# Ordering of the residual-stream buffers on the Vector engine in a seven-stage, hand-synchronised layer pipeline

A Trainium2 kernel in raw Bass, reviewed for correctness before it was run.

## The reference

~~~python
import numpy as np
import jax
import jax.numpy as jnp
def _softmax(x, axis=-1):
    return jax.nn.softmax(x, axis=axis)
def _gelu(x):
    return jax.nn.gelu(x, approximate=True)
def _silu(x):
    return jax.nn.silu(x)
def _sigmoid(x):
    return jax.nn.sigmoid(x)
def _layernorm(x, axis=-1, eps=1e-05):
    m = jnp.mean(x, axis=axis, keepdims=True)
    v = jnp.var(x, axis=axis, keepdims=True)
    return (x - m) / jnp.sqrt(v + eps)
def _scatter_add(tgt, idx, src, axis=0):
    return tgt.at[idx].add(src)
def _segment_sum(src, seg, n):
    return jax.ops.segment_sum(src, seg, n)
kernel_name = 'mk_flamingo_gated_d2_seqx_r8_3041c0'
def setup_inputs(seed: int=0):
    np.random.seed(seed)
    _w = jnp.asarray
    def _rec_inputs():
        import jax
        import jax.numpy as jnp
        _rk = jax.random.key(seed)
        x = 0.0002417 + 0.9998 * jax.random.normal(jax.random.fold_in(_rk, 1), (32, 128, 128), jnp.float32)
        _lenS = 128 - jax.random.randint(jax.random.fold_in(_rk, 7), (32,), 0, max(1, 128 // 4) + 1, jnp.int32)
        _lenS2 = 128 - jax.random.randint(jax.random.fold_in(_rk, 8), (32,), 0, max(1, 128 // 4) + 1, jnp.int32)
        _ctx_1024P = jax.random.normal(jax.random.fold_in(_rk, 11), (32, 16, 128), jnp.float32)
        _ctx_1024c = jax.random.dirichlet(jax.random.fold_in(_rk, 511), 0.3 * jnp.ones((16,), jnp.float32), (32, 128))
        _ctx_1024t = jnp.einsum('bsk,bkd->bsd', _ctx_1024c, _ctx_1024P)
        _ctx_1024t = _ctx_1024t * jax.lax.rsqrt(jnp.mean(jnp.square(_ctx_1024t)) + 1e-12) * 0.953939
        ctx_1024 = 7.22013e-05 + 1.00017 * (_ctx_1024t + 0.3 * jax.random.normal(jax.random.fold_in(_rk, 611), (32, 128, 128), jnp.float32))
        _validS = jnp.arange(128)[None, :] < _lenS[:, None]
        _validS2 = jnp.arange(128)[None, :] < _lenS2[:, None]
        _causal = jnp.tril(jnp.ones((128, 128), dtype=bool))
        mask_BxS2_bk0 = jnp.logical_not(jnp.broadcast_to(_validS2[:, :], (32, 128)))
        _g = jax.random.normal(jax.random.fold_in(_rk, 9001), (2, 2), jnp.float32)
        _g = jnp.sign(_g) * jnp.maximum(jnp.abs(_g), 1.0) + (_g == 0) * 1.0
        g_xattn = _g[0]
        g_ffn = _g[1]
        return (x, ctx_1024, mask_BxS2_bk0, g_xattn, g_ffn)
    x, ctx_1024, mask_BxS2_bk0, g_xattn, g_ffn = _rec_inputs()
    def _L0_xattn_setup():
        import jax, jax.numpy as jnp
        import numpy as np
        EMB = 128
        HEADS = 16
        HEAD_DIM = EMB // HEADS
        key = jax.random.key(seed)
        ks = jax.random.split(key, 12)
        B, S = (4, 256)
        scale = 1.0 / np.sqrt(EMB)
        inp = {'values': jax.random.normal(ks[0], (B, S, EMB), jnp.float32), 'keys': jax.random.normal(ks[1], (B, S, EMB), jnp.float32), 'query': jax.random.normal(ks[2], (B, S, EMB), jnp.float32), 'Wv': jax.random.normal(ks[3], (EMB, EMB), jnp.float32) * scale, 'bv': jnp.zeros((EMB,), jnp.float32), 'Wk': jax.random.normal(ks[4], (EMB, EMB), jnp.float32) * scale, 'bk': jnp.zeros((EMB,), jnp.float32), 'Wq': jax.random.normal(ks[5], (EMB, EMB), jnp.float32) * scale, 'bq': jnp.zeros((EMB,), jnp.float32), 'Wo': jax.random.normal(ks[6], (EMB, EMB), jnp.float32) * scale, 'bo': jnp.zeros((EMB,), jnp.float32)}
        return inp
    _L0_xattn_all = _L0_xattn_setup()
    _L0_xattn_in = {k: v for k, v in _L0_xattn_all.items() if k in ('Wv', 'bv', 'Wk', 'bk', 'Wq', 'bq', 'Wo', 'bo')}
    del _L0_xattn_all
    def _L0_ffn_setup():
        import jax, jax.numpy as jnp
        import numpy as np
        B, C, D, O = (4, 512, 128, 128)
        PROJ = 32
        RANKS = [1, 2, 4, 8]
        E = len(RANKS)
        CLAMP_MAX = float(np.log(1.0 / 0.01))
        def _l2norm(v, axis):
            return v / jnp.maximum(jnp.linalg.norm(v, axis=axis, keepdims=True), 1e-12)
        key = jax.random.key(seed)
        ks = jax.random.split(key, 16)
        inp = {'x': jax.random.normal(ks[0], (B, C, D), dtype=jnp.float32), 'W': jax.random.normal(ks[1], (O, D), dtype=jnp.float32) / np.sqrt(D), 'Wp': jax.random.normal(ks[2], (PROJ, D), dtype=jnp.float32) / np.sqrt(D), 'bp': jnp.zeros((PROJ,), dtype=jnp.float32), 'sim': jax.random.normal(ks[3], (PROJ, E), dtype=jnp.float32) * 0.01, 'temp': jnp.full((1,), np.log(1.0 / 0.5), dtype=jnp.float32)}
        for i, r in enumerate(RANKS):
            inp[f'Wd{i}'] = jax.random.normal(ks[4 + 2 * i], (r, D), dtype=jnp.float32) / r
            inp[f'Wu{i}'] = jax.random.normal(ks[5 + 2 * i], (O, r), dtype=jnp.float32) * 0.01
        return inp
    _L0_ffn_all = _L0_ffn_setup()
    _L0_ffn_in = {k: v for k, v in _L0_ffn_all.items() if k in ('W', 'Wp', 'bp', 'sim', 'temp', 'Wd0', 'Wu0', 'Wd1', 'Wu1', 'Wd2', 'Wu2', 'Wd3', 'Wu3')}
    del _L0_ffn_all
    def _L1_xattn_setup():
        import jax, jax.numpy as jnp
        import numpy as np
        DIM = 128
        HEADS = 8
        DIM_HEAD = 64
        INNER = HEADS * DIM_HEAD
        LN_EPS = 1e-05
        def _layernorm(x, g, b):
            mu = jnp.mean(x, axis=-1, keepdims=True)
            var = jnp.var(x, axis=-1, keepdims=True)
            return (x - mu) * jax.lax.rsqrt(var + LN_EPS) * g + b
        key = jax.random.key(seed)
        ks = jax.random.split(key, 8)
        b, n, m = (4, 256, 64)
        x = jax.random.normal(ks[0], (b, n, DIM), dtype=jnp.float32)
        media = jax.random.normal(ks[1], (b, m, DIM), dtype=jnp.float32)
        media_mask = jax.random.randint(ks[2], (b, m), 0, 2).astype(jnp.bool_)
        media_mask = media_mask.at[:, 0].set(True)
        ln_g = jnp.ones((DIM,), jnp.float32)
        ln_b = jnp.zeros((DIM,), jnp.float32)
        s = 0.02
        Wq = jax.random.normal(ks[3], (DIM, INNER), jnp.float32) * s
        Wkv = jax.random.normal(ks[4], (DIM, 2 * INNER), jnp.float32) * s
        Wo = jax.random.normal(ks[5], (INNER, DIM), jnp.float32) * s
        return {'x': x, 'media': media, 'media_mask': media_mask, 'ln_g': ln_g, 'ln_b': ln_b, 'Wq': Wq, 'Wkv': Wkv, 'Wo': Wo}
    _L1_xattn_all = _L1_xattn_setup()
    _L1_xattn_in = {k: v for k, v in _L1_xattn_all.items() if k in ('ln_g', 'ln_b', 'Wq', 'Wkv', 'Wo')}
    del _L1_xattn_all
    def _L1_ffn_setup():
        import jax, jax.numpy as jnp
        import numpy as np
        E = 8
        K = 2
        CAPACITY_FACTOR = 1.25
        key = jax.random.key(seed)
        ks = jax.random.split(key, 4)
        B, T, C, H = (8, 256, 128, 512)
        x = jax.random.normal(ks[0], (B, T, C), jnp.float32)
        Wr = jax.random.normal(ks[1], (C, E), jnp.float32) * 0.02
        br = jnp.zeros((E,), jnp.float32)
        W1 = jax.random.normal(ks[2], (E, C, H), jnp.float32) * 0.02
        b1 = jnp.zeros((E, H), jnp.float32)
        W2 = jax.random.normal(ks[3], (E, H, C), jnp.float32) * 0.02
        b2 = jnp.zeros((E, C), jnp.float32)
        return {'x': x, 'Wr': Wr, 'br': br, 'W1': W1, 'b1': b1, 'W2': W2, 'b2': b2}
    _L1_ffn_all = _L1_ffn_setup()
    _L1_ffn_in = {k: v for k, v in _L1_ffn_all.items() if k in ('Wr', 'br', 'W1', 'b1', 'W2', 'b2')}
    del _L1_ffn_all
    return {'x': x, 'ctx_1024': ctx_1024, 'mask_BxS2_bk0': mask_BxS2_bk0, 'g_xattn': g_xattn, 'g_ffn': g_ffn, 'L0_xattn_Wv': _L0_xattn_in['Wv'], 'L0_xattn_bv': _L0_xattn_in['bv'], 'L0_xattn_Wk': _L0_xattn_in['Wk'], 'L0_xattn_bk': _L0_xattn_in['bk'], 'L0_xattn_Wq': _L0_xattn_in['Wq'], 'L0_xattn_bq': _L0_xattn_in['bq'], 'L0_xattn_Wo': _L0_xattn_in['Wo'], 'L0_xattn_bo': _L0_xattn_in['bo'], 'L0_ffn_W': _L0_ffn_in['W'], 'L0_ffn_Wp': _L0_ffn_in['Wp'], 'L0_ffn_bp': _L0_ffn_in['bp'], 'L0_ffn_sim': _L0_ffn_in['sim'], 'L0_ffn_temp': _L0_ffn_in['temp'], 'L0_ffn_Wd0': _L0_ffn_in['Wd0'], 'L0_ffn_Wu0': _L0_ffn_in['Wu0'], 'L0_ffn_Wd1': _L0_ffn_in['Wd1'], 'L0_ffn_Wu1': _L0_ffn_in['Wu1'], 'L0_ffn_Wd2': _L0_ffn_in['Wd2'], 'L0_ffn_Wu2': _L0_ffn_in['Wu2'], 'L0_ffn_Wd3': _L0_ffn_in['Wd3'], 'L0_ffn_Wu3': _L0_ffn_in['Wu3'], 'L1_xattn_ln_g': _L1_xattn_in['ln_g'], 'L1_xattn_ln_b': _L1_xattn_in['ln_b'], 'L1_xattn_Wq': _L1_xattn_in['Wq'], 'L1_xattn_Wkv': _L1_xattn_in['Wkv'], 'L1_xattn_Wo': _L1_xattn_in['Wo'], 'L1_ffn_Wr': _L1_ffn_in['Wr'], 'L1_ffn_br': _L1_ffn_in['br'], 'L1_ffn_W1': _L1_ffn_in['W1'], 'L1_ffn_b1': _L1_ffn_in['b1'], 'L1_ffn_W2': _L1_ffn_in['W2'], 'L1_ffn_b2': _L1_ffn_in['b2']}
def reference(x, ctx_1024, mask_BxS2_bk0, g_xattn, g_ffn, L0_xattn_Wv, L0_xattn_bv, L0_xattn_Wk, L0_xattn_bk, L0_xattn_Wq, L0_xattn_bq, L0_xattn_Wo, L0_xattn_bo, L0_ffn_W, L0_ffn_Wp, L0_ffn_bp, L0_ffn_sim, L0_ffn_temp, L0_ffn_Wd0, L0_ffn_Wu0, L0_ffn_Wd1, L0_ffn_Wu1, L0_ffn_Wd2, L0_ffn_Wu2, L0_ffn_Wd3, L0_ffn_Wu3, L1_xattn_ln_g, L1_xattn_ln_b, L1_xattn_Wq, L1_xattn_Wkv, L1_xattn_Wo, L1_ffn_Wr, L1_ffn_br, L1_ffn_W1, L1_ffn_b1, L1_ffn_W2, L1_ffn_b2):
    import jax
    import jax.numpy as jnp
    def _L0_xattn_ref(values, keys, query, Wv, bv, Wk, bk, Wq, bq, Wo, bo):
        import jax, jax.numpy as jnp
        import numpy as np
        EMB = 128
        HEADS = 16
        HEAD_DIM = EMB // HEADS
        B, S, _ = values.shape
        v = values @ Wv.T + bv
        k = keys @ Wk.T + bk
        q = query @ Wq.T + bq
        v = v.reshape(B, S, HEADS, HEAD_DIM)
        k = k.reshape(B, S, HEADS, HEAD_DIM)
        q = q.reshape(B, S, HEADS, HEAD_DIM)
        scores = jnp.einsum('bshd,bsgd->bshg', q, k) * HEAD_DIM ** (-0.5)
        attn = jax.nn.softmax(scores, axis=-1)
        out = jnp.einsum('bshg,bsgd->bshd', attn, v)
        out = out.reshape(B, S, EMB)
        return out @ Wo.T + bo
    def _L0_ffn_ref(x, W, Wp, bp, sim, temp, Wd0, Wu0, Wd1, Wu1, Wd2, Wu2, Wd3, Wu3):
        import jax, jax.numpy as jnp
        import numpy as np
        B, C, D, O = (4, 512, 128, 128)
        PROJ = 32
        RANKS = [1, 2, 4, 8]
        E = len(RANKS)
        CLAMP_MAX = float(np.log(1.0 / 0.01))
        def _l2norm(v, axis):
            return v / jnp.maximum(jnp.linalg.norm(v, axis=axis, keepdims=True), 1e-12)
        base = jnp.einsum('bcd,od->bco', x, W)
        xf = x.reshape(-1, x.shape[-1])
        proj = _l2norm(xf @ Wp.T + bp, axis=1)
        simn = _l2norm(sim, axis=0)
        scale = jnp.exp(jnp.minimum(temp, CLAMP_MAX))
        logits = proj @ simn * scale
        lw = jax.nn.softmax(logits, axis=1)
        top1 = jnp.argmax(lw, axis=1)
        ret = jnp.where(jnp.arange(E)[None, :] == top1[:, None], lw, 0.0)
        ret = ret.reshape(x.shape[0], x.shape[1], E)
        downs = (Wd0, Wd1, Wd2, Wd3)
        ups = (Wu0, Wu1, Wu2, Wu3)
        l = jnp.stack([jnp.einsum('bcr,or->bco', jnp.einsum('bcd,rd->bcr', x, d), u) for d, u in zip(downs, ups)], axis=2)
        res = jnp.sum(ret[..., None] * l, axis=2)
        return base + res
    def _L1_xattn_ref(x, media, media_mask, ln_g, ln_b, Wq, Wkv, Wo):
        import jax, jax.numpy as jnp
        import numpy as np
        DIM = 128
        HEADS = 8
        DIM_HEAD = 64
        INNER = HEADS * DIM_HEAD
        LN_EPS = 1e-05
        def _layernorm(x, g, b):
            mu = jnp.mean(x, axis=-1, keepdims=True)
            var = jnp.var(x, axis=-1, keepdims=True)
            return (x - mu) * jax.lax.rsqrt(var + LN_EPS) * g + b
        scale = DIM_HEAD ** (-0.5)
        xn = _layernorm(x, ln_g, ln_b)
        q = xn @ Wq
        kv = media @ Wkv
        k, v = jnp.split(kv, 2, axis=-1)
        def split_heads(t):
            b_, s_, _ = t.shape
            return t.reshape(b_, s_, HEADS, DIM_HEAD).transpose(0, 2, 1, 3)
        q, k, v = (split_heads(q) * scale, split_heads(k), split_heads(v))
        sim = jnp.einsum('bhid,bhjd->bhij', q, k)
        neg_inf = jnp.finfo(sim.dtype).min
        sim = jnp.where(media_mask[:, None, None, :], sim, neg_inf)
        attn = jax.nn.softmax(sim, axis=-1)
        out = jnp.einsum('bhij,bhjd->bhid', attn, v)
        out = out.transpose(0, 2, 1, 3).reshape(x.shape[0], x.shape[1], INNER)
        return out @ Wo
    def _L1_ffn_ref(x, Wr, br, W1, b1, W2, b2):
        import jax, jax.numpy as jnp
        import numpy as np
        E = 8
        K = 2
        CAPACITY_FACTOR = 1.25
        B, T, C = x.shape
        cap = max(1, int(T / E * CAPACITY_FACTOR))
        probs = jax.nn.softmax(x @ Wr + br, axis=-1)
        topk_p, topk_e = jax.lax.top_k(probs, K)
        e_flat = topk_e.reshape(B, T * K)
        p_flat = topk_p.reshape(B, T * K)
        oh = jax.nn.one_hot(e_flat, E, dtype=jnp.int32)
        pos_all = jnp.cumsum(oh, axis=1) - oh
        pos = jnp.take_along_axis(pos_all, e_flat[:, :, None], axis=2)[:, :, 0]
        keep = pos < cap
        b_idx = jnp.arange(B)[:, None]
        flat_idx = (e_flat * B + b_idx) * cap + jnp.minimum(pos, cap - 1)
        x_rep = jnp.broadcast_to(x[:, :, None, :], (B, T, K, C)).reshape(B, T * K, C)
        buf = jnp.zeros((E * B * cap, C), x.dtype).at[flat_idx.reshape(-1)].add((x_rep * keep[:, :, None].astype(x.dtype)).reshape(-1, C))
        buf = buf.reshape(E, B * cap, C)
        h = jax.nn.relu(jnp.einsum('enc,ech->enh', buf, W1) + b1[:, None, :])
        y = jnp.einsum('enh,ehc->enc', h, W2) + b2[:, None, :]
        y_tok = y.reshape(E * B * cap, C)[flat_idx.reshape(-1)].reshape(B, T * K, C)
        y_tok = y_tok * (p_flat * keep.astype(x.dtype))[:, :, None]
        return y_tok.reshape(B, T, K, C).sum(axis=2)
    x = x + jnp.tanh(g_xattn[0]) * _L0_xattn_ref(ctx_1024, ctx_1024, _layernorm(x, axis=-1), L0_xattn_Wv, L0_xattn_bv, L0_xattn_Wk, L0_xattn_bk, L0_xattn_Wq, L0_xattn_bq, L0_xattn_Wo, L0_xattn_bo)
    x = x + jnp.tanh(g_ffn[0]) * _L0_ffn_ref(_layernorm(x, axis=-1), L0_ffn_W, L0_ffn_Wp, L0_ffn_bp, L0_ffn_sim, L0_ffn_temp, L0_ffn_Wd0, L0_ffn_Wu0, L0_ffn_Wd1, L0_ffn_Wu1, L0_ffn_Wd2, L0_ffn_Wu2, L0_ffn_Wd3, L0_ffn_Wu3)
    x = x + jnp.tanh(g_xattn[1]) * _L1_xattn_ref(_layernorm(x, axis=-1), ctx_1024, mask_BxS2_bk0, L1_xattn_ln_g, L1_xattn_ln_b, L1_xattn_Wq, L1_xattn_Wkv, L1_xattn_Wo)
    x = x + jnp.tanh(g_ffn[1]) * _L1_ffn_ref(_layernorm(x, axis=-1), L1_ffn_Wr, L1_ffn_br, L1_ffn_W1, L1_ffn_b1, L1_ffn_W2, L1_ffn_b2)
    return x
_drawn_inputs = setup_inputs
def setup_inputs(seed=0):
    import zlib
    import numpy as np
    out = dict(_drawn_inputs(seed))
    spreads = {'g_ffn': (-1.0, 0.6),
     'L0_xattn_bv': (0.0, 0.278),
     'L0_xattn_bk': (0.0, 0.359),
     'L0_xattn_bq': (0.0, 0.31),
     'L0_xattn_bo': (0.0, 0.1),
     'L0_ffn_bp': (0.0, 0.8),
     'L1_xattn_ln_g': (1.0, 0.6),
     'L1_xattn_ln_b': (0.0, 0.8),
     'L1_ffn_br': (0.0, 0.727),
     'L1_ffn_b1': (0.0, 0.8),
     'L1_ffn_b2': (0.0, 0.693)}
    factors = {'L0_ffn_Wp': 3.634,
     'L0_ffn_sim': 3.455,
     'L0_ffn_Wd0': 4.061,
     'L0_ffn_Wu0': 3.759,
     'L0_ffn_Wd1': 6.974,
     'L0_ffn_Wu1': 6.934,
     'L0_ffn_Wd2': 8.0,
     'L0_ffn_Wu2': 8.0,
     'L0_ffn_Wd3': 8.0,
     'L0_ffn_Wu3': 8.0,
     'L1_xattn_Wq': 8.0,
     'L1_ffn_Wr': 4.44,
     'L1_ffn_W1': 8.0,
     'L1_ffn_W2': 6.425}
    for name, (base, spread) in spreads.items():
        noise = np.random.default_rng([zlib.crc32(name.encode()), seed]).standard_normal(out[name].shape)
        drawn = base * np.exp(spread * noise) if base else spread * noise
        out[name] = jnp.asarray(drawn.astype(out[name].dtype))
    for name, factor in factors.items():
        out[name] = (out[name] * factor).astype(out[name].dtype)
    return out
~~~

## The kernel before

This version failed with a data race:

~~~text
RaceCondition: Single-core race (core 0)
WRITE(x2) without proper synchronization with prior op READ(x2) which is DVE instruction #1793, but this WRITE is only synchronized with DVE instructions through #1791.
Prior Instruction I-3800 : DVE TensorTensor wait:S[y1_mm]>=29 out=[dt.float32@x3_set+3584:[[4096, 128], [1, 128]]] in=[dt.float32@x2_set:[[256, 128], [1, 128]], dt.float32@psX_set:[[512, 128], [1, 128]]] op=AluOpType.add  update:S[x3_ready]++1
Current Instruction I-3802 : DVE TensorTensor wait:S[res0_mm]>=31 out=[dt.float32@x2_set:[[256, 128], [1, 128]]] in=[dt.float32@x1b_set:[[256, 128], [1, 128]], dt.float32@psB_set+384:[[512, 128], [1, 128]]] op=AluOpType.add  update:S[x2_ready]++1
~~~

Parts that the change does not touch are left out, as marked.

~~~python
from contextlib import ExitStack
import concourse.bass as bass
from concourse import mybir
ALU = mybir.AluOpType
ACT = mybir.ActivationFunctionType
F32 = mybir.dt.float32
BF16 = mybir.dt.bfloat16
U8 = mybir.dt.uint8
U32 = mybir.dt.uint32
X = mybir.AxisListType.X
ds = bass.ds
P = 128
B = 32
H0, D0 = 16, 8
H1, D1 = 8, 64
RANKS = (1, 2, 4, 8)
NR = sum(RANKS)
PROJ = 32
E = 8
HID = 512
HC = HID // P
CAP = 20
ES = E * CAP
HALF = ES // 2
MASKED = -float(2.0 ** 100)
CLAMP = 4.605170185988092
A1, A2, B1, B2, C1, C2, DD = range(7)
STAGES = 7
STEPS = B + STAGES - 1
LN_STAGES = (A1, B1, C1, DD)
def build(nc, a, out):
    ctx = ExitStack()
    with ctx:
        def sb(name, shape, dt=F32):
            return ctx.enter_context(nc.sbuf_tensor(name, shape, dt))
        def bank(name):
            return ctx.enter_context(nc.psum_tensor(name, [P, 512], F32))
        def sem(name):
            return ctx.enter_context(nc.semaphore(name))
# ... lines 40 to 180 left out
        names = ("xb_ready qkv_mm qkv_ready qk_prod s0_ready mx0_ready s0m_ready e0_ready sum0_ready rs0_ready av_prod "
# ... lines 182 to 185 left out
                 "m2_ready mr2_ready msplit_ready m_turned mT_ready "
                 "sT_mm0 sT_mm1 p_ready0 p_ready1 pv_mm rs1_ready o1_ready o1_turned o1T_ready y1_mm x3_ready "
                 "router_mm lgD_ready top_ready idx_ready idxf_ready first_ready chosen_ready chosenb_ready dlD_ready "
                 "exD_ready rsD_ready gD_ready gate_ready pos_mm slot_ready disp_ready comb_ready disp_mm comb_turned "
                 "bufT_ready combT_ready").split()
        S = {n: sem(n) for n in names}
        N_CONST = 34
# ... lines 193 to 233 left out
        E_LOOP = E // 2
        HB = B * CAP // 2
# ... lines 236 to 478 left out
        def _(pe):
# ... lines 480 to 490 left out
            def step(i, par, t):
# ... lines 492 to 507 left out
                step_done(pe, ln_xn, t)
                done(pe, S["x3_ready"], t - 1 - C2)
                for n in range(lo, hi):
                    last = nc.tensor.transpose(psX[:, n * P:(n + 1) * P], xn[:, n, :], ident[:, :])
# ... lines 512 to 659 left out
        def _(dve):
            tt, ts = nc.vector.tensor_tensor, nc.vector.tensor_scalar
            dve.wait_ge(s_const, 16 * N_CONST)
            dve.wait_ge(s_setup_pe, 1)
            ts(simrn[:, :], psB[0:PROJ, 0:NR], 1e-24, None, ALU.max).then_inc(s_setup_dve, 1)
            ts(temp[:, :], temp[:, :], CLAMP, None, ALU.min).then_inc(s_setup_dve, 1)
            dve.wait_ge(s_setup_pool, 7)
            dve.wait_ge(s_setup_act, 1)
            nc.vector.scalar_tensor_tensor(sim15[:, :], simrn[:, :], tscale[:, 0:1], sim15[:, :], ALU.mult, ALU.mult)
            nc.vector.tensor_copy(bpwide[:, :], bpcol[:, 0:1].broadcast_to([PROJ, P])).then_inc(s_setup_dve, 1)
            dve.wait_ge(s_tanh, 1)
            ts(wo0[:, :], wo0[:, :], tg[:, 0:1], None, ALU.mult)
            ts(bo0[:, :], bo0[:, :], tg[:, 0:1], None, ALU.mult)
            ts(wffn0[:, 0:P], wffn0[:, 0:P], tg[:, 2:3], None, ALU.mult)
            ts(wu0[:, :], wu0[:, :], tg[0:NR, 2:3], None, ALU.mult)
            ts(wo1[:, :, :], wo1[:, :, :], tg[:, 1:2], None, ALU.mult)
            nc.vector.memset(bffn0[:, PROJ + NR:], 0.0).then_inc(s_setup_dve, 1)
            dve.wait_ge(s_setup_pe, 2)
            nc.vector.tensor_copy(wffn0[:, P + PROJ:P + PROJ + NR], psQ[:, 0:NR]).then_inc(s_setup_dve, 1)
            dve.wait_ge(s_setup_pe, 3)
            nc.vector.tensor_copy(bffn0[:, PROJ:PROJ + NR], psX[:, 0:NR]).then_inc(s_setup_dve, 1)
            dve.wait_ge(s_setup_pe, 4)
            ts(bq1[:, :], psD[:, 0:4], float(D1) ** -0.5, None, ALU.mult).then_inc(s_setup_dve, 1)
            ts(wq1[:, :], wq1[:, :], ln_g[:, 0:1], float(D1) ** -0.5, ALU.mult, ALU.mult).then_inc(s_setup_dve, 1)
            nc.vector.memset(first[:, :], 0.0).then_inc(s_setup_dve, 1)
            def step(i, par, t):
                lo, hi = ln_slots(t)
                if live(t, A1):
                    loaded(dve, x_loaded, i, par, A1)
                if live(t, B1):
                    done(dve, S["x1_ready"], t - B1)
                if live(t, C1):
                    done(dve, S["x2_ready"], t - C1)
                if live(t, DD):
                    done(dve, S["x3_ready"], t - DD)
                for n in range(lo, hi):
                    last = nc.vector.bn_stats(stats[:, n, :], ln_input(n, i, par))
                last.then_inc(ln_stats, 1)
                dve.wait_ge(ln_stats, t + 1)
                step_done(dve, ln_v1, t - 1)
                if live(t, B2):
                    k, p = t - B2, (par - B2) % 2
                    done(dve, S["ss_ready"], k)
                    done(dve, S["rn_ready"], k - 1)
                    ts(ssm[:, :], ss[:, p:p + 1], 1e-24, None, ALU.max).then_inc(S["ssm_ready"], 1)
                for n in range(lo, hi):
                    last = nc.vector.bn_aggr(mv[:, n, :], stats[:, n, :])
                last.then_inc(ln_mv, 1)
                if live(t, A2):
                    k, p = t - A2, (par - A2) % 2
                    done(dve, S["qkv_ready"], k)
                    pqk = prod_qk[:, :].rearrange("p (h g d) -> p h g d", h=H0, g=H0)
                    qv = bc(qkv[:, p, 0:P].rearrange("p (h d) -> p h d", h=H0), 2, H0)
                    kv = bc(qkv[:, p, P:2 * P].rearrange("p (g d) -> p g d", g=H0), 1, H0)
                    tt(pqk, qv, kv, ALU.mult).then_inc(S["qk_prod"], 1)
                step_done(dve, ln_rstd, t)
                dve.wait_ge(ln_mv, t + 1)
                step_done(dve, ln_turned, t - 1)
                done(dve, S["disp_mm"], t - 1 - DD)
                for n in range(lo, hi):
                    last = ts(xn[:, n, :], ln_input(n, i, par), mv[:, n, 0:1], rstd[:, n:n + 1], ALU.subtract, ALU.mult)
                last.then_inc(ln_xn, 1)
                if live(t, A2):
                    k = t - A2
                    done(dve, S["qk_prod"], k)
                    nc.vector.reduce_sum(s0[:, :], prod_qk[:, :].rearrange("p (s d) -> p s d", d=D0), X).then_inc(S["s0_ready"], 1)
                    done(dve, S["s0_ready"], k)
                    s3 = s0[:, :].rearrange("p (h g) -> p h g", h=H0)
                    nc.vector.reduce_max(mx0[:, :], s3, X).then_inc(S["mx0_ready"], 1)
                    done(dve, S["mx0_ready"], k)
                    done(dve, S["e0_ready"], k - 1)
                    tt(s0m[:, :].rearrange("p (h g) -> p h g", h=H0), s3, bc(mx0[:, :], 2, H0),
                       ALU.subtract).then_inc(S["s0m_ready"], 1)
                if live(t, C2):
                    k = t - C2
                    done(dve, S["pv_mm"], k)
                    done(dve, S["o1_turned"], k - 1)
                    kv2 = [kb[:, 0:4 * (D1 + 1)].rearrange("p (h d) -> p h d", h=4) for kb in (K2, K3)]
                    for n in range(2):
                        last = nc.vector.reciprocal(rs1[:, 4 * n:4 * n + 4], kv2[n][:, :, D1])
                    last.then_inc(S["rs1_ready"], 1)
                    done(dve, S["rs1_ready"], k)
                    for n in range(2):
                        last = tt(o1[:, 4 * n:4 * n + 4, :], kv2[n][:, :, 0:D1], bc(rs1[:, 4 * n:4 * n + 4], 2, D1), ALU.mult)
                    last.then_inc(S["o1_ready"], 1)
                if live(t, A1):
                    done(dve, S["qkv_mm"], t)
                    done(dve, S["av_prod"], t - 2)
                    tt(qkv[:, par, :], psQ[:, 0:3 * P], bqkv0[:, :], ALU.add).then_inc(S["qkv_ready"], 1)
                if live(t, B1):
                    k, p = t - B1, (par - B1) % 2
                    done(dve, S["ffn0_mm"], k)
                    done(dve, S["ss_ready"], k - 2)
                    tt(pj[:, p, :], psB[:, P:P + PROJ + 2 * NR], bffn0[:, :], ALU.add).then_inc(S["pj_ready"], 1)
                if live(t, C1):
                    k, p = t - C1, (par - C1) % 2
                    dve.wait_ge(mask_loaded[p], 32 * (i + (par - C1) // 2 + 1))
                    done(dve, S["p_ready1"], k - 2)
                    ts(mcol[:, p:p + 1], mcol8[:, p:p + 1], -MASKED, MASKED, ALU.mult, ALU.add).then_inc(S["mcol_ready"], 1)
                    done(dve, S["s1_mm"], k - 2)
                    ts(mrow[:, p, :], mrow8[:, p, :], -MASKED, MASKED, ALU.mult, ALU.add).then_inc(S["mrow_ready"], 1)
                if live(t, DD):
                    k = t - DD
                    done(dve, S["router_mm"], k)
                    tt(lgD[:, :], psD[:, 0:E], br[:, :], ALU.add).then_inc(S["lgD_ready"], 1)
                    done(dve, S["lgD_ready"], k)
                if live(t, B1):
                    k, p = t - B1, (par - B1) % 2
                    done(dve, S["ffn0_mm"], k)
                    tt(x1b[:, p, :], x1[:, p, :], psB[:, 0:P], ALU.add).then_inc(S["x1b_ready"], 1)
                if live(t, DD):
                    k = t - DD
                    nc.vector.max(top8[:, :], lgD[:, :]).then_inc(S["top_ready"], 1)
                    done(dve, S["top_ready"], k)
                    done(dve, S["exD_ready"], k - 1)
                    ts(dlD[:, :], lgD[:, :], top8[:, 0:1], None, ALU.subtract).then_inc(S["dlD_ready"], 1)
                    nc.vector.max_index(idx8[:, :], top8[:, :], lgD[:, :]).then_inc(S["idx_ready"], 1)
                    done(dve, S["idx_ready"], k)
                    nc.vector.tensor_copy(idxf[:, :], idx8[:, 0:2]).then_inc(S["idxf_ready"], 1)
                    done(dve, S["idxf_ready"], k)
                    ts(first[:, :], iota8[:, :], idxf[:, 0:1], None, ALU.is_equal).then_inc(S["first_ready"], 1)
                    done(dve, S["first_ready"], k)
                    nc.vector.scalar_tensor_tensor(chosen[:, :], iota8[:, :], idxf[:, 1:2], first[:, :], ALU.is_equal,
                                                   ALU.add).then_inc(S["chosen_ready"], 1)
                    done(dve, S["chosen_ready"], k)
                    done(dve, S["pos_mm"], k - 1)
                    nc.vector.tensor_copy(chosenb[:, :], chosen[:, :]).then_inc(S["chosenb_ready"], 1)
                if live(t, A2):
                    k = t - A2
                    done(dve, S["e0_ready"], k)
                    nc.vector.reduce_sum(sum0[:, :], e0[:, :].rearrange("p (h g) -> p h g", h=H0), X).then_inc(S["sum0_ready"], 1)
                    done(dve, S["sum0_ready"], k)
                    nc.vector.reciprocal(rs0[:, :], sum0[:, :]).then_inc(S["rs0_ready"], 1)
                if live(t, B2):
                    k, p = t - B2, (par - B2) % 2
                    done(dve, S["rn_ready"], k)
                    done(dve, S["pj_ready"], k)
                    ts(lgB[:, :], pj[:, p, PROJ:PROJ + NR], rn[:, 0:1], None, ALU.mult).then_inc(S["lgB_ready"], 1)
                    done(dve, S["lgB_ready"], k)
                    nc.vector.reduce_max(mxB[:, :], lgB[:, :], X).then_inc(S["mxB_ready"], 1)
                    done(dve, S["mxB_ready"], k)
                    done(dve, S["exB_ready"], k - 1)
                    ts(dlB[:, :], lgB[:, :], mxB[:, 0:1], None, ALU.subtract).then_inc(S["dlB_ready"], 1)
                    done(dve, S["dlB_ready"], k)
                    nc.vector.scalar_tensor_tensor(kk[:, :], dlB[:, :], 0.0, key15[:, :], ALU.is_ge,
                                                   ALU.mult).then_inc(S["kk_ready"], 1)
                    done(dve, S["kk_ready"], k)
                    nc.vector.reduce_max(km[:, :], kk[:, :], X).then_inc(S["km_ready"], 1)
                if live(t, C1):
                    k = t - C1
                    done(dve, S["s1_mm"], k)
                    done(dve, S["mr1_ready"], k - 1)
                    for n in range(2):
                        last = nc.vector.reduce_max(mx1[:, n::2], (K2, K3)[n][:, :].rearrange("p (h n) -> p h n", h=4), X)
                    last.then_inc(S["mx1_ready"], 1)
                if live(t, B2):
                    k, p = t - B2, (par - B2) % 2
                    done(dve, S["exB_ready"], k)
                    tt(exw[:, :], exB[:, :], share15[:, :], ALU.mult).then_inc(S["exw_ready"], 1)
                    done(dve, S["exw_ready"], k)
                    nc.vector.reduce_sum(smB[:, :], exw[:, :], X).then_inc(S["smB_ready"], 1)
                    done(dve, S["smB_ready"], k)
                    nc.vector.reciprocal(rsB[:, :], smB[:, :]).then_inc(S["rsB_ready"], 1)
                    done(dve, S["rsB_ready"], k)
                    done(dve, S["km_ready"], k)
                    ts(oh15[:, :], kk[:, :], km[:, 0:1], rsB[:, 0:1], ALU.is_equal, ALU.mult).then_inc(S["oh15_ready"], 1)
                    done(dve, S["oh15_ready"], k)
                    done(dve, S["dw_turned"], k - 1)
                    tt(dw[:, :], oh15[:, :], pj[:, p, PROJ + NR:], ALU.mult).then_inc(S["dw_ready"], 1)
                if live(t, DD):
                    k = t - DD
                    done(dve, S["exD_ready"], k)
                    nc.vector.reciprocal(rsD[:, :], smD[:, :]).then_inc(S["rsD_ready"], 1)
                    done(dve, S["rsD_ready"], k)
                    ts(gD[:, :], exD[:, :], rsD[:, 0:1], tg[:, 3:4], ALU.mult, ALU.mult).then_inc(S["gD_ready"], 1)
                    done(dve, S["gD_ready"], k)
                    tt(gate[:, :], gD[:, :], chosen[:, :], ALU.mult).then_inc(S["gate_ready"], 1)
                    done(dve, S["pos_mm"], k)
                    nc.vector.scalar_tensor_tensor(slot[:, :], psD[:, E:2 * E], 1.0, chosen[:, :], ALU.add,
                                                   ALU.mult).then_inc(S["slot_ready"], 1)
                    done(dve, S["slot_ready"], k)
                    done(dve, S["disp_mm"], k - 1)
                    tt(disp[:, :, :], bc(iota_slot[:, :], 1, E), bc(slot[:, :], 2, CAP), ALU.is_equal).then_inc(S["disp_ready"], 1)
                    done(dve, S["disp_ready"], k)
                    done(dve, S["gate_ready"], k)
                    done(dve, S["comb_turned"], k - 1)
                    tt(comb[:, :, :], disp[:, :, :], bc(gate[:, :], 2, CAP), ALU.mult).then_inc(S["comb_ready"], 1)
                if live(t, C2):
                    k, p = t - C2, (par - C2) % 2
                    done(dve, S["y1_mm"], k)
                    tt(x3_at(k), x2[:, p, :], psX[:, 0:P], ALU.add).then_inc(S["x3_ready"], 1)
                if live(t, A2):
                    k = t - A2
                    done(dve, S["av_prod"], k)
                    nc.vector.reduce_sum(o0[:, :], prod_av[:, :].rearrange("p (c g) -> p c g", g=H0), X).then_inc(S["o0_ready"], 1)
                    done(dve, S["o0_ready"], k)
                    done(dve, S["rs0_ready"], k)
                    done(dve, S["o0_turned"], k - 1)
                    tt(o0n[:, :].rearrange("p (h d) -> p h d", h=H0), o0[:, :].rearrange("p (h d) -> p h d", h=H0),
                       bc(rs0[:, :], 2, D0), ALU.mult).then_inc(S["o0n_ready"], 1)
                if live(t, B2):
                    k, p = t - B2, (par - B2) % 2
                    done(dve, S["res0_mm"], k)
                    tt(x2[:, p, :], x1b[:, p, :], psB[:, 384:512], ALU.add).then_inc(S["x2_ready"], 1)
                if live(t, A2):
                    k, p = t - A2, (par - A2) % 2
                    done(dve, S["y0_mm"], k)
                    done(dve, S["xb_ready"], k)
                    tt(x1[:, p, :], xb[:, p, :], psQ[:, 0:P], ALU.add).then_inc(S["x1_ready"], 1)
            steps(dve, step)
            def expert(e):
                for half in range(2):
                    dve.wait_ge(e_y_mm[half], e + 1)
                    r = slice(half * B // 2, (half + 1) * B // 2)
                    dst = yT[:, r, e, :] if isinstance(e, int) else yT[:, r, ds(e, 1), :].rearrange("p b a s -> p b (a s)")
                    bias = b2c[:, e:e + 1] if isinstance(e, int) else b2c[:, ds(e, 1)]
                    ts(dst, (psX, psQ)[half][:, 0:HB].rearrange("p (b s) -> p b s", s=CAP), bias, None,
                       ALU.add).then_inc(e_y_ready[half], 1)
            with dve.Fori(0, E) as e:
                expert(e)
            dve.wait_ge(S["combT_ready"], B)
            dve.wait_ge(e_y_ready[1], E)
            def gather(i, p, k):
                if not (isinstance(k, int) and k < 2):
                    dve.wait_ge(f_turned, k - 1)
                src = yT[:, k, :, :] if isinstance(k, int) else yT[:, ds(k, 1), :, :].rearrange("p a e s -> p (a e) s")
                ts(yTs[:, p, :].rearrange("p (e s) -> p e s", e=E), src, 1.0, None, ALU.mult).then_inc(f_yTs, 1)
                if not (isinstance(k, int) and k < 2):
                    dve.wait_ge(f_mm, k - 1)
                src = combT[:, k, :, :] if isinstance(k, int) else combT[:, ds(k, 1), :, :].rearrange("p a c n -> p (a c) n")
                ts(combs[:, p, :, :], src, 1.0, None, ALU.mult).then_inc(f_combs, 1)
            def finish(i, p, k):
                dve.wait_ge(f_mm, k + 1)
                if not (isinstance(k, int) and k < 2):
                    dve.wait_ge(f_stored[p], 16 * i)
                tt(o_out[:, p, :], x3_at(k), (K2, K3)[p][:, 0:P], ALU.add).then_inc(f_out, 1)
            gather(0, 0, 0)
            gather(0, 1, 1)
            finish(0, 0, 0)
            gather(1, 0, 2)
            finish(0, 1, 1)
            with dve.Fori(1, B // 2 - 1) as i:
                gather(i, 1, 2 * i + 1)
                finish(i, 0, 2 * i)
                gather(i, 0, 2 * i + 2)
                finish(i, 1, 2 * i + 1)
            gather(B // 2 - 1, 1, B - 1)
            finish(B // 2 - 1, 0, B - 2)
            finish(B // 2 - 1, 1, B - 1)
def kernel(**inputs):
    import numpy as np
    import concourse.bacc as bacc
    from concourse.bass_utils import run_bass_kernel_spmd
    def t(name):
        return np.ascontiguousarray(np.asarray(inputs[name]).T)
    f32 = np.float32
    import ml_dtypes
    bf16 = ml_dtypes.bfloat16
    arange = np.arange
    arrays = {
        "x": np.asarray(inputs["x"]),
        "ctxT": np.ascontiguousarray(np.asarray(inputs["ctx_1024"]).transpose(0, 2, 1)),
        "mask": np.asarray(inputs["mask_BxS2_bk0"]),
        "g_xattn": np.asarray(inputs["g_xattn"]), "g_ffn": np.asarray(inputs["g_ffn"]),
        "wqkv0T": np.concatenate([t("L0_xattn_Wq"), t("L0_xattn_Wk"), t("L0_xattn_Wv")], axis=1),
        "bqkv0": np.concatenate([np.asarray(inputs[f"L0_xattn_b{c}"]) for c in "qkv"]),
        "wo0T": t("L0_xattn_Wo"), "bo0": np.asarray(inputs["L0_xattn_bo"]),
        "w0T": t("L0_ffn_W"), "wp0T": t("L0_ffn_Wp"), "wp0": np.asarray(inputs["L0_ffn_Wp"]),
        "bp0": np.asarray(inputs["L0_ffn_bp"]), "temp": np.asarray(inputs["L0_ffn_temp"]),
        "sim15": np.repeat(np.asarray(inputs["L0_ffn_sim"]), RANKS, axis=1),
        "wd0T": np.concatenate([t(f"L0_ffn_Wd{n}") for n in range(4)], axis=1),
        "wu0T": np.concatenate([t(f"L0_ffn_Wu{n}") for n in range(4)], axis=0),
        "ln_g": np.asarray(inputs["L1_xattn_ln_g"]), "ln_b": np.asarray(inputs["L1_xattn_ln_b"]),
        "wq1": np.asarray(inputs["L1_xattn_Wq"]), "wkv1": np.asarray(inputs["L1_xattn_Wkv"]),
        "wo1": np.asarray(inputs["L1_xattn_Wo"]),
        "wr": np.asarray(inputs["L1_ffn_Wr"]), "br": np.asarray(inputs["L1_ffn_br"]),
        "W1": np.asarray(inputs["L1_ffn_W1"]), "W2": np.asarray(inputs["L1_ffn_W2"]),
        "b1T": np.ascontiguousarray(np.asarray(inputs["L1_ffn_b1"]).reshape(E, HC, P).transpose(0, 2, 1)),
        "b2T": t("L1_ffn_b2"),
        "ident": np.eye(P, dtype=f32), "identb": np.eye(P, dtype=f32).astype(bf16),
        "before": (arange(P)[:, None] < arange(P)[None, :]).astype(bf16),
        "minus_head": np.broadcast_to(-(arange(3 * H1)[:, None, None] % H1 == arange(H1)[None, :, None]).astype(f32),
                                      (3 * H1, H1, P)).astype(bf16),
        "ones_row": np.ones((1, P), f32).astype(bf16),
        "iota8": np.broadcast_to(arange(E, dtype=f32), (P, E)).copy(),
        "iota_slot": np.broadcast_to(arange(1, CAP + 1, dtype=f32), (P, CAP)).copy(),
        "key15": np.broadcast_to(np.repeat(arange(4, 0, -1).astype(f32), RANKS), (P, NR)).copy(),
        "share15": np.broadcast_to(np.repeat(1.0 / np.array(RANKS, f32), RANKS).astype(f32), (P, NR)).copy(),
        "ln_mul": np.broadcast_to(np.array([1, 1, 1 + 1e-5, 1], f32), (P, 4)).copy(),
        "ln_add": np.broadcast_to(np.array([1e-5, 1e-5, 1e-10, 1e-5], f32), (P, 4)).copy(),
    }
    nc = bacc.Bacc("TRN2", target_bir_lowering=False, num_devices=1)
    feed, args = {}, {}
    for name, arr in arrays.items():
        feed[f"in_{name}"] = arr
        args[name] = nc.dram_tensor(f"in_{name}", arr.shape, mybir.dt.from_np(arr.dtype), kind="ExternalInput").ap()
    out = nc.dram_tensor("out_0", (B, P, P), F32, kind="ExternalOutput").ap()
    build(nc, args, out)
    r = run_bass_kernel_spmd(nc, [feed], core_ids=[0])
    return r.results[0]["out_0"]
~~~

## The change

The kernel runs two gated cross-attention and feed-forward layers over 32 batch items as a seven-stage software pipeline, with hand-placed semaphores between the engines. The residual after the first layer, `x2`, is held in two slots, and stage C2 reads a slot to form `x3` before stage B2 refills that slot for an item two later. The change makes the B2 write wait on `x3_ready` for item `k - 2`, so that the read of the old contents has completed before the slot is overwritten.

~~~diff
--- before.py
+++ after.py
@@ -859,8 +859,9 @@
                        bc(rs0[:, :], 2, D0), ALU.mult).then_inc(S["o0n_ready"], 1)
                 if live(t, B2):
                     k, p = t - B2, (par - B2) % 2
                     done(dve, S["res0_mm"], k)
+                    done(dve, S["x3_ready"], k - 2)
                     tt(x2[:, p, :], x1b[:, p, :], psB[:, 384:512], ALU.add).then_inc(S["x2_ready"], 1)
                 if live(t, A2):
                     k, p = t - A2, (par - A2) % 2
                     done(dve, S["y0_mm"], k)
~~~

## The check

The check is the build for the chip, then a run in the instruction-level simulator with its race detector on. The run must end, and the outputs must be finite and agree with the reference within bounds. The ways it can end:

A. it passes
B. a data race: two accesses to the same memory (SBUF, PSUM or DRAM) that nothing orders, a PSUM bank conflict among them
C. a semaphore race: a wait that different increments can meet, or an increment or clear that is not ordered with a wait and can change what the wait sees
D. deadlock or hang: instructions wait on each other for ever, whether the build finds the cycle, the simulator stops, or the run times out
E. NaN or inf turns up in an output or on the way
F. wrong values: finite, but they differ from the reference by more than the check allows
G. a read of memory that was never written or still holds another tile's data, or an access out of bounds
H. the build refuses the kernel: no space, an operand or instruction that the hardware rules do not allow, or a check of the builder such as low-precision accumulation
I. the chip stops the program with an error

## The review, before the run

**The reported race.** In trip t, C2 handles item t-5 and B2 handles item t-3. Both have the same parity, so both touch the same `x2[:, p, :]`. The Vector engine issues `tt(x3_at(k), x2[:, p, :], ...)` first and `tt(x2[:, p, :], x1b..., psB[:, 384:512])` later. Program order on one engine does not order these accesses for the detector.

While A2 is live, its wait on `o0_ready` lies between the two, and it covers every earlier Vector instruction. The report has `y1_mm>=29` and `res0_mm>=31`, so C2 is at item 28, B2 at item 30, and t = 33. A2 would be item 32 there and is dead, so the accidental cover is gone.

**The new wait.** `done(dve, S["x3_ready"], k - 2)` with k = t-3 names item t-5, which is exactly C2's item in this trip.
- At t = 33 it asks for item 28, and at t = 34 for item 29. Both adds come earlier in the same Vector stream.
- At t = 5, the first trip with C2, it asks for item 0. At t = 3 and 4 the index is negative, as `done(dve, S["ss_ready"], k - 2)` already allows in B1.
- It cannot deadlock, because the increment precedes the wait on the same queue.
- In the visible code only the C2 add increments `x3_ready`, once per item, so no other increment can satisfy the wait.

**Hazards across trips on the Vector engine.** `dve.wait_ge(ln_stats, t + 1)` follows `bn_stats` in every trip, so later instructions are ordered after all of trip t-1. That covers `x1b`, `pj`, `rs1`, `lgD`, `chosen`, `kk` and `comb`. `bn_stats` itself comes before that wait. Its `stats` write is covered by the previous trip's `ln_mv` wait, and its inputs by the `x1_ready`, `x2_ready` and `x3_ready` waits.

**Hazards within a trip, with A and B stages dead.**
- The DD chain `lgD`, `top8`, `idx8`, `idxf`, `first`, `chosen`, `slot`, `disp`, `comb` has a wait on each producer. `gate` is also waited for before `comb`.
- The B2 chain `lgB`, `mxB`, `dlB`, `kk`, `km`, `exw`, `smB`, `rsB`, `oh15`, `dw` does too.
- LN for C1 reads `x2` item t-4, which is the other parity from the slot B2 writes.
- The `x1` write for item t-1 reuses item t-3's slot, last read by `x1b` in trip t-1.
- `x3` has 32 slots (offset 3584 = 28 × 128), so nothing is reused.

**PSUM.** PE waits `done(pe, S["x3_ready"], t - 1 - C2)` before its transposes overwrite `psX`. At t = 37 that is item 31, the last one. `step_done(pe, ln_xn, t)` also carries PE past earlier Vector reads of the other banks.

**Tail.**
- `gather` reuses `yTs` after `f_turned >= k-1` and `combs` after `f_mm >= k-1`, two items back.
- `finish` waits `f_mm >= k+1`, and `f_stored[p] >= 16*i` covers exactly the i earlier stores of that slot.
- `yT` is ordered by `e_y_ready[1] >= E`.

**Numerics.**
- `ln_mul` 1+1e-5 and `ln_add` 1e-10 reproduce the two stacked layer norms.
- The mask value -2^100 is exact in bf16 and gives a uniform row when everything is masked.
- `CAP` 20 matches int(128/8 × 1.25), and slots above 20 match no `iota_slot` value.
- Near ties in routing could flip a token, but this is unlikely at fp32 accuracy.

**Least trust.** The earlier run stopped at t = 33, so the remaining drain trips 34 to 37, the expert loop and the combine loop were not exercised there. The PE, Activation and Pool code for those parts is mostly not shown. An implicit order that vanishes when B1, B2 or C1 dies, as A2's did, could remain on one of those engines. The visible Vector code shows no second such gap.

Chances: A 0.65, B 0.18, C 0.03, D 0.04, E 0.01, F 0.06, G 0.01, H 0.01, I 0.01

Forecast: A

## The result

The version passed the check.

## Why

**The repaired pair.** In trip t, C2 handles item t-5 and B2 handles item t-3. Both items have the same parity, so both stages name the same `x2[:, p, :]`. The Vector stream first reads it in `tt(x3_at(k), x2[:, p, :], psX[:, 0:P], ALU.add)` and later writes it in `tt(x2[:, p, :], x1b[:, p, :], psB[:, 384:512], ALU.add)`. The new line `done(dve, S["x3_ready"], k - 2)` waits for item t-5, the item whose read must be finished.

**Why it was needed only late.** The failed run reports `S[y1_mm]>=29` and `S[res0_mm]>=31`. These are C2 on item 28 and B2 on item 30, so t = 28 + 5 = 33 and also 30 + 3 = 33.

While A2 is live, its `done(dve, S["o0_ready"], k)` sits between the read and the write. It waits on an instruction issued after the C2 add, and the tool counts synchronisation "through" an instruction number, so that wait also covers the add. At t = 33, A2 would be on item 32, which does not exist, and the cover is gone.

At t = 34 the same holds for items 29 and 31. From t = 35, B2 is dead. By the printed code, the explicit wait therefore carries the order in these two trips. In trips 5 to 32 it comes on top of A2's cover.

**Why it cannot hang.** The C2 add for item t-5 precedes the wait in the same stream and increments `x3_ready`. At t = 3 and 4 the item index is negative. `done(dve, S["ss_ready"], k - 2)` already uses that form, though the body of `done` is among the lines left out.

**Slips that would have broken it** (not run):
- `k - 1` or `k` would ask for item t-4 or t-3. Their adds come in trips t+1 and t+2 of the same queue, so the engine would wait on itself for ever.
- `k - 3` would ask for item t-6, and the read of item t-5 would stay unordered at t = 33 and 34.
- The wait placed after the `tt` would order nothing for that write.

**Order between trips.** Every trip from t = 0 to 37 has at least one live layer-norm stage: A1 up to 31, B1 up to 33, C1 up to 35 and DD up to 37. So `bn_stats` runs and increments `ln_stats` in every trip, and `dve.wait_ge(ln_stats, t + 1)` after it covers the Vector work of earlier trips. This shared wait protects buffers such as `x1b` and `pj` even in the drain. Without it, each of those buffers would have to be checked for another wait that covers it.

**The psX bank.** The Tensor engine waits `done(pe, S["x3_ready"], t - 1 - C2)` before its transposes overwrite the bank that the C2 add reads.

**The tail.** `finish` waits `f_mm` at `k + 1`, and `f_stored[p]` at `16 * i` for the earlier stores of that output slot. `gather` waits `f_turned` and `f_mm` at `k - 1` before it reuses `yTs` and `combs`.

**What the evidence settles.** Before the change, the detector named this pair and stopped. After it, the whole run ended, free of reported races and with values in bounds. That includes the drain after t = 33, the expert loop and the combine loop, which the failed run had not shown to be clean.

It does not settle how many other pairs rest on an incidental wait, as this one rested on A2's. It also does not settle the reasoning for the engines whose code is largely left out. Only the passing run speaks for those.

## On a chip

No run on a chip is shown, so order is proven only as far as the simulator's race detector models it. The Trainium skill's page "ScalarE: Activation LUTs" gives measured `exp` errors of up to 165 ULP; whether the simulator reproduces those tables, and how much margin the outputs have against the bounds, is not shown.

## The review in hindsight

The forecast was right. The deciding step was to recover the trip from the report, "t = 33", and to see that "A2 would be item 32 there and is dead, so the accidental cover is gone". That explained why an old hazard surfaced only in the drain, and it gave a test to apply to every other Vector buffer: does its order survive when the A and B stages are dead?

The review then checked the new index with numbers: item 0 at t = 5, item 28 at t = 33 and item 29 at t = 34. This closed both the hang and the too-weak wait.

One gap is small but real. The review says the `ln_stats` wait "follows `bn_stats` in every trip" without counting that some layer-norm stage is live in each of the 38 trips. The claim is true, since A1, B1, C1 and DD together span t = 0 to 37, but the cross-trip argument depends on it.

The place it trusted least, the part of the run after t = 33, was a fair choice. The failed run had stopped there, and the code of the other engines is mostly left out. The pass has since cleared it in the simulator.

## What to carry to other kernels

In a hand-synchronised software pipeline, check each buffer's order again for the fill and drain trips. A wait inside one stage can silently order two other stages, and that order vanishes when the stage is no longer live. Program order on one engine is not a wait: the race detector demanded one for a read and a later write on the Vector engine, and the Trainium skill's page "VectorE: DVE Perf Modes" reports stale reads between consecutive dependent Vector instructions. When adding a wait on the engine that also makes the increment, count that the awaited item is produced earlier in that same stream.
